# A change to a kernel

A Trainium2 kernel in raw Bass. Each change is traced through the code before it is run; then its result is given, and at the end why.

## The inputs

From the reference program:

~~~python
kernel_name = 'mk_seq_postln_d2_jaxref_r8_8b5587'
~~~

The reference program's inputs, by name, type and shape:

~~~text
L0_attn_x: float32 [16, 256, 128]
L0_attn_Wq: float32 [128, 128]
L0_attn_Wk: float32 [128, 128]
L0_attn_Wv: float32 [128, 128]
L0_attn_Eq: float32 [129, 8]
L0_attn_Ek: float32 [129, 8]
L0_attn_Ev: float32 [129, 8]
L0_ffn_Wqkv: float32 [6, 128, 3072]
L0_ffn_q_scale: float32 [6, 64]
L0_ffn_k_scale: float32 [6, 64]
L0_ffn_Wo: float32 [6, 1024, 128]
L0_ffn_ln_g: float32 [6, 128]
L0_ffn_ln_b: float32 [6, 128]
L0_ffn_W1: float32 [6, 128, 682]
L0_ffn_b1: float32 [6, 682]
L0_ffn_W2: float32 [6, 341, 128]
L0_ffn_b2: float32 [6, 128]
L1_attn_Wqkv: float32 [128, 384]
L1_attn_bqkv: float32 [384]
L1_attn_Wout: float32 [128, 128]
L1_attn_bout: float32 [128]
L1_ffn_gate_w: float32 [128, 8]
L1_ffn_w1: float32 [8, 128, 64]
L1_ffn_b1: float32 [8, 64]
L1_ffn_w2: float32 [8, 64, 128]
L1_ffn_b2: float32 [8, 128]
~~~

## The kernel

This version passes the check below. Parts that the changes do not touch are left out, as marked.

~~~python
from contextlib import ExitStack
import numpy as np
import concourse.bass as bass
from concourse import mybir
F32 = mybir.dt.float32
BF16 = mybir.dt.bfloat16
F32R = mybir.dt.float32r
ALU = mybir.AluOpType
ACT = mybir.ActivationFunctionType
AX = mybir.AxisListType
P = 128
B, S, D = 16, 256, 128
LT = S // P
NT = B * LT
H, HD = 16, 8
# ... lines 16 to 20 left out
NLB = P // LB
NG, GC = 4, P // 4
# ... lines 23 to 28 stand in the diff
NPR = NEXP // 2
EPS = 1e-5
NEG = -1e30
def shape_constants():
# ... lines 33 to 42 left out
    part, channel = p[:, None, None] // GC, p[:, None, None] % GC
    spread = channel == np.arange(4)[None, :, None] * HD + p[None, None, :] % HD
# ... lines 45 to 53 stand in the diff
    freqs = (t[:, None] * inv_freq[None, :]).astype(f)
    freqs = np.concatenate([freqs, freqs], -1)
# ... lines 56 to 77 left out
    at, count = {}, {}
    bank_of = {name: k % banks for k, name in enumerate(orders["loop"])}
    for part, order in orders.items():
        at[part], count[part] = {}, [0] * banks
# ... lines 82 to 89 left out
        r, number = at[part][name]
        return r, (0 if part == "first" else i * loop[r] + first[r]) + number + 1
    return fill, lambda n: [n * c for c in loop]
def build_program(nc, T, out):
    ctx = ExitStack()
    with ctx:
        def sb(stack, name, shape, dt=F32):
            return stack.enter_context(nc.sbuf_tensor(name, shape, dt))
        def sem(name):
            return ctx.enter_context(nc.semaphore(name))
        def dram(name, shape):
            return nc.dram_tensor(name, shape, F32, kind="Internal")
        X = sb(ctx, "X", [P, NT, D])
        XR = sb(ctx, "XR", [P, NT, D])
        ident = sb(ctx, "ident", [P, P])
        ident_bf = sb(ctx, "ident_bf", [P, P], BF16)
# ... lines 106 to 111 left out
        psum = ctx.enter_context(nc.psum_tensor("psum", [P, 8, 512], F32))
        bank = [psum[:, i, :] for i in range(8)]
# ... lines 114 to 118 left out
        with ExitStack() as st:
# ... lines 120 to 127 left out
            VW, YW = 8 * HD, 1 + 24 * HD
# ... lines 129 to 260 left out
            with nc.Block() as block:
# ... lines 262 to 279 left out
                def _(pe):
                    def sequence(part, b):
                        def room(name):
                            r, number = ring_fill(part, b, name)
                            pe.wait_ge(ring_free[r], number)
                            return ring[r], ring_full[r]
                        def out_of(name):
                            r, number = ring_fill(part, b, name)
                            pe.wait_ge(ring_free[r], number + 1)
# ... lines 289 to 330 left out
                        def scores(s, blocks=()):
# ... lines 332 to 336 left out
                            if lt == 0:
                                pe.wait_ge(diag_ok, b * 4 + (hq + 1 if hq < 2 else 4))
# ... lines 339 to 341 left out
                            def contents(mt):
# ... lines 343 to 345 left out
                                for n in range(NLB):
                                    blk = mt * NLB + n
                                    v = lt * P - blk * LB + S - LB
                                    nc.tensor.matmul(o[mt][:, :, n * LB:(n + 1) * LB], eq_tab[:, v:v + P],
                                                     k_blk[:, hs, blk * LB:(blk + 1) * LB], start=False, stop=False,
                                                     skip_group_check=True)
                                    if n == NLB // 2 - 1 and hq > 0:
# ... lines 353 to 359 stand in the diff
                                spread_block(next(blocks, None))
                            if hq == 0:
# ... lines 362 to 449 left out
                        def take(name):
                            r, number = ring_fill(part, b, name)
                            act.wait_ge(ring_full[r], number)
                            return ring[r], ring_free[r]
# ... lines 454 to 481 left out
                        def exps(s):
                            act.wait_ge(bias_ok, b * 8 + s + 1)
                            for h in range(4):
                                last = nc.scalar.activation(
                                    probs[:, s % 2, h, :].rearrange("p (t m) -> p t m", t=LT),
                                    score[s % 2][:, :, h * P:(h + 1) * P], ACT.Exp,
                                    bias=nbias[:, s % 2, h:h + 1], scale=SCALE_A)
                            last.then_inc(exp_done, 1)
# ... lines 490 to 531 left out
                        def take(name):
                            r, number = ring_fill(part, b, name)
                            dve.wait_ge(ring_full[r], number)
                            return ring[r], ring_free[r]
# ... lines 536 to 643 left out
        def layer_norm(tag, residual=None, load=None, keep=None, store=None):
            GT = 8
            with ExitStack() as st:
# ... lines 647 to 656 left out
                with nc.Block() as block:
# ... lines 658 to 705 left out
                    if keep is not None:
                        @block.scalar
                        def _(act):
                            with act.Fori(0, NT // GT) as g:
                                tiles = bass.ds(g * GT, GT)
                                act.wait_ge(normed, (g + 1) * GT)
                                nc.scalar.copy(keep[:, tiles, :], X[:, tiles, :]).then_inc(kept, 1)
        oa_tiles = oa.rearrange("b t k l a h d -> (k l) (b t) (a h d)")
        layer_norm("ln1", residual=XR, load=oa_tiles, keep=XR)
        with ExitStack() as st:
# ... lines 716 to 721 left out
            w1 = sb(st, "b_w1", [P, 2 * FF])
            w2 = sb(st, "b_w2", [P, 3, D])
# ... lines 724 to 751 stand in the diff
            xn = sb(st, "b_xn", [P, 2, LT, D])
            xnT = sb(st, "b_xnT", [P, 2, S])
            gel = sb(st, "b_gel", [P, 2, 3, S])
            hid = sb(st, "b_hid", [P, 2, 3, S])
            c_ld, wa_ld, wf_ld = sem("b_c_ld"), sem("b_wa_ld"), sem("b_wf_ld")
            gains = sem("b_gains")
            x_copied, x_full, hi_done, lo_done = sem("b_x_copied"), sem("b_x_full"), sem("b_hi_done"), sem("b_lo_done")
            w_split = sem("b_w_split")
# ... lines 760 to 769 stand in the diff
                sem("b_x_ffn"), sem("b_st_done"), sem("b_mv_done"), sem("b_var_done"), sem("b_rstd_done"),
# ... lines 771 to 776 left out
            NB = B // 2
            SEQ = 4
            NS = 2 * SEQ
            SLOTS = {"first": range(-4, 0), "loop": range(NS), "last": range(NS)}
            def valid(part, step):
                return {"first": step >= 0, "loop": True, "last": step < NS}[part]
# ... lines 783 to 792 stand in the diff
            ring_count = {part: [0] * NR for part in SLOTS}
            for part in SLOTS:
                for j in SLOTS[part]:
                    fills = slot_fills(part, j)
# ... lines 797 to 801 left out
            RF, RL = ring_count["first"], ring_count["loop"]
            assert all(ring_count["last"][r] == RL[r] - RF[r] for r in range(NR))
# ... lines 804 to 809 stand in the diff
                    for name, t in (("rot_cos", cos0), ("rot_sin", sin0)):
# ... lines 811 to 832 stand in the diff
            ring = [bank[i] for i in (2, 5, 6, 7)]
            fring = bank[6:8]
            NP = NB
            with nc.Block() as block:
# ... lines 837 to 843 stand in the diff
                            sp.dma_start(qk_gain[:, i, :], T[n][bass.ds(l, 1), :].broadcast_to((P, BD))).then_inc(wa_ld, 16)
                        def fetch(b):
# ... lines 846 to 851 stand in the diff
                        w2_d = T["L0_ffn_W2"][l]
                        sp.dma_start(w2[:, 0:2, :], w2_d[0:256, :].rearrange("(k p) c -> p k c", p=P)).then_inc(wf_ld, 16)
                        sp.dma_start(w2[0:FCH[2], 2, :], w2_d[256:FF, :]).then_inc(wf_ld, 16)
                        for part in range(2):
# ... lines 856 to 858 left out
                            sp.dma_start(b1[0:FCH[2], 3 * part + 2:3 * part + 3],
                                         b1_d[256:FF].rearrange("(p k) -> p k", k=1),
                                         allow_slow_non_contiguous=True).then_inc(wf_ld, 16)
# ... lines 862 to 867 stand in the diff
                        for c in range(3):
# ... lines 869 to 873 left out
                            nc.gpsimd.tensor_tensor(w_lo[:, cs], wqkv[:, cs], w_hi[:, cs].bitcast(F32),
                                                    ALU.subtract).then_inc(w_split, 1)
# ... lines 876 to 887 stand in the diff
                                                        rnorm[:, i, :, None].broadcast_to((P, 16, BD)),
# ... lines 889 to 896 left out
                def _(pe):
                    with pe.Fori(0, DEPTH) as l:
                        def room(part, b, name):
                            i, number = ring_fill(part, l, b, name)
                            pe.wait_ge(ring_free[i], number)
                            return ring[i], ring_full[i]
                        def out_of(part, b, name):
                            i, number = ring_fill(part, l, b, name)
                            pe.wait_ge(ring_free[i], number + 1)
# ... lines 906 to 920 left out
                        def project(part, b, s, m, before):
# ... lines 922 to 932 left out
                            if before:
                                pe.wait_ge(t_done, m - 1)
# ... lines 935 to 939 left out
                            by_low(bank[0], 0).then_inc(qk_full, 1)
                            r, full = room(part, b, ("v", s))
                            by_high(r, 2)
# ... lines 943 to 1006 stand in the diff
                            for p in range(4):
# ... lines 1008 to 1010 left out
                            last.then_inc(full, 1)
                        def through_wo(part, b, s):
                            out_of(part, b, ("oT", s))
                            r, full = room(part, b, ("w", s))
                            for p in range(4):
                                last = nc.tensor.matmul(r[:, 0:D], oT[:, p, :], wo[:, 4 * (s % SEQ // 2) + p, :],
                                                        start=(p == 0), stop=(p == 3))
                            last.then_inc(full, 1)
                        def slots(part, b):
                            ok = lambda step: valid(part, step)
                            for j in SLOTS[part]:
# ... lines 1022 to 1029 left out
                                    turn_outputs(part, b, j, m)
                                if ok(j + 1):
# ... lines 1032 to 1044 stand in the diff
                        with pe.Fori(0, NB - 1) as b:
                            slots("loop", b)
# ... lines 1047 to 1050 left out
                        def shift_x(part, i, pair, q):
                            r, full = pair_room(part, i, q, "x")
                            r3 = r[:, 0:S].rearrange("p (t c) -> p t c", t=LT)
                            first = pair * 2 * LT + q * LT
                            half = D // 2
# ... lines 1056 to 1114 left out
                def _(act):
                    with act.Fori(0, DEPTH) as l:
# ... lines 1117 to 1121 left out
                        def take(part, b, name):
                            i, number = ring_fill(part, l, b, name)
                            act.wait_ge(ring_full[i], number)
                            return ring[i], ring_free[i]
                        def turned_x(seq):
# ... lines 1127 to 1129 left out
                            nc.scalar.copy(xT_hi[64:128, 1:S], r[64:128, 0:S - 1]).then_inc(hi_done, 1)
                        def turned_qk(part, b, s):
# ... lines 1132 to 1170 stand in the diff
                                m = (l * NB + b) * NS + j + 1
                                if part == "first" and j == -SEQ:
# ... lines 1173 to 1190 stand in the diff
                        slots("last", NB - 1)
                        def gates(i, q):
# ... lines 1193 to 1216 left out
                def _(dve):
                    for f in (*ring_free, *fr_free):
# ... lines 1219 to 1225 stand in the diff
                        lo, hi = slice(0, BD // 2), slice(BD // 2, BD)
                        nc.vector.tensor_tensor(cosg[:, :, :, :], cos0[:, :, :, :], g2(slice(0, BD)), ALU.mult).then_inc(gains, 1)
                        nc.vector.tensor_tensor(sing[:, :, :, lo], sin0[:, :, :, lo], g2(hi), ALU.mult).then_inc(gains, 1)
                        nc.vector.tensor_tensor(sing[:, :, :, hi], sin0[:, :, :, hi], g2(lo), ALU.mult).then_inc(gains, 1)
                        def take(part, b, name):
                            i, number = ring_fill(part, l, b, name)
                            dve.wait_ge(ring_full[i], number)
                            return ring[i], ring_free[i]
                        def rest_of_x(seq):
                            dve.wait_ge(hi_done, seq + 1)
                            r = bank[0]
                            nc.vector.tensor_tensor(xT_lo[0:64, 0:S], r[0:64, 0:S], xT_hi[0:64, 0:S].bitcast(F32),
                                                    ALU.subtract)
# ... lines 1239 to 1257 stand in the diff
                            tab = lambda g, c, w: g[:, t, :, None, c].broadcast_to((P, 2, 8, w))
                            if two_back:
                                dve.wait_ge(rot_done, m - 2)
                            nc.vector.tensor_tensor(t14, x4, tab(cosg, slice(0, BD), BD), ALU.mult)
# ... lines 1262 to 1297 stand in the diff
                                dve.wait_ge(rs_done, 2 * (m - 1) + half + 1)
                                nc.vector.tensor_tensor(o[:, :, :].rearrange("p (q a) d -> p a q d", a=2)[:, half, :, :],
                                                        r4[:, :, 0:BD],
                                                        rs[:, hs, None].broadcast_to((P, 4, BD)),
                                                        ALU.mult).then_inc(o_done, 1)
                                dve.wait_ge(o_done, 2 * (m - 1) + half + 1)
                                dve.sem_inc(free, 1)
                        def slots(part, b):
                            ok = lambda step: valid(part, step)
                            for j in SLOTS[part]:
                                m = (l * NB + b) * NS + j + 1
# ... lines 1309 to 1322 stand in the diff
                        slots("first", 0)
# ... lines 1324 to 1329 stand in the diff
                            dve.wait_ge(fr_full[q], pair_fill(part, l, i, "x"))
                            nc.vector.memset(pause[:, :], 0.0)
# ... lines 1332 to 1338 left out
                            nc.vector.tensor_scalar(fvar[:, q, :], mv[:, q, :, 1], EPS, None,
                                                    ALU.add).then_inc(var_done, 1)
# ... lines 1341 to 1387 left out
        with ExitStack() as st:
# ... lines 1389 to 1406 left out
            ld = sem("c_ld")
# ... lines 1408 to 1438 left out
            CS = 4 * LT
# ... lines 1440 to 1484 left out
                        def room(name):
                            _, number = misc_fill(part, b, name)
                            pe.wait_ge(misc_free, number)
                            return misc
                        def out_of(name):
                            _, number = misc_fill(part, b, name)
                            pe.wait_ge(misc_free, number + 1)
# ... lines 1492 to 1559 left out
                            r = room(("oT", tile))
# ... lines 1561 to 1563 left out
                            out_of(("oT", tile))
# ... lines 1565 to 1599 left out
                        def take(name):
                            _, number = misc_fill(part, b, name)
                            act.wait_ge(misc_full, number)
# ... lines 1603 to 1614 left out
                        def exps(s, m):
                            act.wait_ge(max_ok, m)
                            for h in range(4):
                                last = nc.scalar.activation(
                                    probs[:, s % 2, h, :].rearrange("p (t m) -> p t m", t=LT),
                                    score[s % 2][:, :, h * P:(h + 1) * P], ACT.Exp, bias=nmax[:, s % 2, h:h + 1])
                            last.then_inc(exp_done, 1)
# ... lines 1622 to 1651 left out
                        def take(name):
                            _, number = misc_fill(part, b, name)
                            dve.wait_ge(misc_full, number)
# ... lines 1655 to 1690 left out
                            take(("oT", tile))
                            nc.vector.tensor_copy(oT[:, :], misc[:, 0:P]).then_inc(misc_free, 1)
                        def residual(tile):
                            take(("w", tile))
                            xt = X[:, bass.ds(b * 2 * LT + tile, 1), :].rearrange("p a c -> p (a c)")
                            nc.vector.tensor_tensor(xt, misc[:, 0:D], xt, ALU.add).then_inc(misc_free, 1)
# ... lines 1697 to 1905 left out
                    def residual(n, q):
                        dve.wait_ge(o_full, n + 1)
                        xt = X[:, bass.ds(n * LT, LT), :].rearrange("p a c -> p (a c)")
                        nc.vector.tensor_tensor(xt, o_b[q][:, 0:LT * D], xt, ALU.add).then_inc(o_out, 1)
# ... lines 1910 to 1941 left out
~~~

## The check

Each version is built for the chip and then run in the instruction-level simulator with its race detector on. The run must end, and the outputs must be finite and agree with the reference within bounds. A version can fail by a data race, a semaphore race, a deadlock, NaN or inf, wrong values, a read of memory that it has not written, or a refusal by the build. The simulator fills memory that was never written with NaN and refuses most reads of bytes that still belong to an earlier tile.

## Change 1, to the kernel above

~~~diff
--- before.py
+++ after.py
@@ -23,6 +23,7 @@
 TABW = NREX - LB + 1
 DEPTH, BH, BD, WIN = 6, 16, 64, 32
 INNER = BH * BD
+QB = P // WIN
 FF = int(D * 4 * 2 / 3)
 FCH = [128, 128, FF - 256]
 NEXP, EH = 8, 64
@@ -45,9 +46,10 @@
     c["sum_q"] = (spread & (part % 2 == 0)).reshape(P, 4 * P).astype(f)
     c["sum_k"] = (spread & (part < 2)).reshape(P, 4 * P).astype(f)
     c["causal"] = np.where(p[None, :] > p[:, None], f(-125), f(0)).astype(f)
-    i, j = p[:, None], p[None, :]
-    c["window_own"] = np.where((j > i) | (i > j + WIN), f(NEG), f(0)).astype(f)
-    c["window_prev"] = np.where(i > np.arange(WIN)[None, :], f(NEG), f(0)).astype(f)
+    i, j = p[:, None] % WIN, np.arange(2 * WIN)[None, :]
+    outside = (j < i) | (j > i + WIN)
+    c["window"] = np.where(outside, f(NEG), f(0)).astype(f)
+    c["window_first"] = np.where(outside | ((p[:, None] < WIN) & (j < WIN)), f(NEG), f(0)).astype(f)
     half = np.arange(0, BD, 2, dtype=f)
     inv_freq = (f(1) / np.power(f(10000), half / f(BD))).astype(f)
     t = np.arange(S, dtype=f)
@@ -353,7 +355,7 @@
                                         spread_block(next(blocks, None))
                             def add_relative_keys(mt):
                                 for h in range(4):
-                                    last = nc.tensor.matmul(o[mt][:, h, :], relk[:, mt, hq * 4 + h, :], ident[:, :],
+                                    last = nc.tensor.matmul(o[mt][:, h, :], relk[:, mt, hq * 4 + h, :], ident[:, :], is_transpose=True,
                                                             start=False, stop=(h == 3), skip_group_check=True)
                                 if mt == LT - 1:
                                     last.then_inc(score_full, 1)
@@ -724,28 +726,24 @@
             b1 = sb(st, "b_b1", [P, 6])
             lng, lnb = sb(st, "b_lng", [P, 1]), sb(st, "b_lnb", [P, 1])
             shift_in, shift_over = sb(st, "b_shift_in", [P, P]), sb(st, "b_shift_over", [P, P])
-            masks0 = sb(st, "b_masks0", [P, P + WIN])
-            own_bf = sb(st, "b_own_bf", [P, P], BF16)
-            prev_bf = sb(st, "b_prev_bf", [P, WIN], BF16)
+            masks0 = sb(st, "b_masks0", [P, LT, 2 * WIN])
+            masks_bf = sb(st, "b_masks_bf", [P, LT, 2 * WIN], BF16)
             sq = sb(st, "b_sq", [P, 2 * 8 * BD])
             ss = sb(st, "b_ss", [P, 2, 16])
             rnorm = sb(st, "b_rnorm", [P, 2, 16])
             t1, t2 = sb(st, "b_t1", [P, 2, 16, BD]), sb(st, "b_t2", [P, 2, 16, BD])
             rot, qk = sb(st, "b_rot", [P, 2, 16, BD]), sb(st, "b_qk", [P, 2, 16, BD])
-            v = sb(st, "b_v", [P, 2 * 4, 8, BD + 1])
+            NV, VR = 4, 4 * (BD + 1)
+            v = sb(st, "b_v", [P, NV, 2, 4, BD + 1])
+            v_win = sb(st, "b_v_win", [P, NV, QB, 4, BD + 1])
             qTs = sb(st, "b_qTs", [P, 4, P])
-            kT = sb(st, "b_kT", [P, LT, 4, P])
-            k_tail = sb(st, "b_k_tail", [P, 4, 2, WIN])
-            m_own, m_prev = sb(st, "b_m_own", [P, 8]), sb(st, "b_m_prev", [WIN, 8])
-            pr = sb(st, "b_pr", [P, 2, 8, P])
-            pp0 = sb(st, "b_pp0", [WIN, 8, WIN])
-            pp = sb(st, "b_pp", [WIN, 8, P])
-            prT = sb(st, "b_prT", [P, 8, P])
-            ppT = sb(st, "b_ppT", [P, 8, WIN])
+            kT = sb(st, "b_kT", [P, 4, WIN + S])
+            m_own = sb(st, "b_m_own", [P, 2, 4])
+            pr = sb(st, "b_pr", [P, 2, 4, 2, 2 * WIN])
+            prT = sb(st, "b_prT", [P, 4, P])
             rs = sb(st, "b_rs", [P, 8])
             o = sb(st, "b_o", [P, 8, BD])
             oT = sb(st, "b_oT", [P, 4, P])
-            w_out = sb(st, "b_w_out", [P, D])
             st6 = sb(st, "b_st6", [P, 2, LT, 6])
             mv = sb(st, "b_mv", [P, 2, LT, 2])
             fvar, frstd = sb(st, "b_fvar", [P, 2, LT]), sb(st, "b_frstd", [P, 2, LT])
@@ -760,10 +758,11 @@
             qk_full, sq_done, ss_done = sem("b_qk_full"), sem("b_sq_done"), sem("b_ss_done")
             floor_done, rn_done, t_done, rot_done, qk_done = (
                 sem("b_floor_done"), sem("b_rn_done"), sem("b_t_done"), sem("b_rot_done"), sem("b_qk_done"))
-            sc_full, mo_done, mp_done, mx_done, sub_done, exp_done = (
-                sem("b_sc_full"), sem("b_mo_done"), sem("b_mp_done"), sem("b_mx_done"), sem("b_sub_done"),
-                sem("b_exp_done"))
-            rs_done, o_done, x_attn = sem("b_rs_done"), sem("b_o_done"), sem("b_x_attn")
+            sc_full, mo_done, sub_done, exp_done = (sem("b_sc_full"), sem("b_mo_done"), sem("b_sub_done"),
+                                                    sem("b_exp_done"))
+            v_done, win_ld = sem("b_v_done"), [sem(f"b_win_ld{i}") for i in range(NV)]
+            rs_done, o_done, pv_done, attn_done = (sem("b_rs_done"), sem("b_o_done"), sem("b_pv_done"),
+                                                   sem("b_attn_done"))
             ring_full = [sem(f"b_ring_full{i}") for i in range(4)]
             ring_free = [sem(f"b_ring_free{i}") for i in range(4)]
             x_ffn, st_done, mv_done, var_done, rstd_done, xn_done = (
@@ -783,10 +782,8 @@
             def x_follows(part, j):
                 return part != "last" and j % SEQ == SEQ - 1
             def slot_fills(part, j):
-                fills = [("q", j + 2), ("k", j + 2), ("v", j + 4), ("oT", j)]
-                probs = [("p0", j + 1), ("p1", j + 1)]
-                fills += probs + [("prev", j + 2)] if j % 2 else [("pp", j + 1)] + probs
-                fills += [("w", j), ("o0", j + 1), ("o1", j + 1)]
+                fills = [("q", j + 2), ("k", j + 2), ("v", j + 4), ("oT", j), ("p", j + 1), ("w", j), ("o0", j + 1),
+                         ("o1", j + 1)]
                 return [f if valid(part, f[1]) else None for f in fills]
             NR = 4
             ring_at = {part: {} for part in SLOTS}
@@ -804,6 +801,9 @@
             def ring_fill(part, l, b, name):
                 i, number = ring_at[part][name]
                 return i, l * (NB * RL[i]) + (0 if part == "first" else b * RL[i] + RF[i]) + (number + 1)
+            WIN_DMAS = (8, 10)
+            def windows_loaded(engine, s, seqs):
+                engine.wait_ge(win_ld[s % NV], seqs * (16 * WIN_DMAS[s % 2]))
             with nc.Block() as block:
                 @block.sync
                 def _(sp):
@@ -811,22 +811,21 @@
                         sp.dma_start(t[:, :, :, :].rearrange("p t a d -> p (t a d)"), T[name]).then_inc(c_ld, 16)
                     sp.dma_start(shift_in[:, :], T["shift_in"]).then_inc(c_ld, 16)
                     sp.dma_start(shift_over[:, :], T["shift_over"]).then_inc(c_ld, 16)
-                    sp.dma_start(masks0[:, 0:P], T["window_own"]).then_inc(c_ld, 16)
-                    sp.dma_start(masks0[:, P:P + WIN], T["window_prev"]).then_inc(c_ld, 16)
+                    sp.dma_start(masks0[:, 0, :], T["window_first"]).then_inc(c_ld, 16)
+                    sp.dma_start(masks0[:, 1, :], T["window"]).then_inc(c_ld, 16)
                     sp.wait_ge(c_ld, 96)
                 @block.gpsimd
                 def _(pool):
-                    nc.gpsimd.memset(v[:, :, :, :], 1.0)
-                    nc.gpsimd.memset(k_tail[:, :, :, :], 0.0)
-                    nc.gpsimd.memset(pp[:, :, :], 0.0)
+                    nc.gpsimd.memset(v[:, :, :, :, :], 1.0)
+                    nc.gpsimd.memset(v_win[:, :, :, :, :], 0.0)
+                    nc.gpsimd.memset(kT[:, :, 0:WIN], 0.0)
                     nc.gpsimd.memset(hid[:, :, 2, :], 1.0)
                 @block.vector
                 def _(dve):
                     for part in (xT_hi, xT_lo):
                         nc.vector.memset(part[64:128, 0:1].bitcast(F32), 0.0)
                     dve.wait_ge(c_ld, 96)
-                    nc.vector.tensor_copy(own_bf[:, :], masks0[:, 0:P])
-                    nc.vector.tensor_copy(prev_bf[:, :], masks0[:, P:P + WIN])
+                    nc.vector.tensor_copy(masks_bf[:, :, :], masks0[:, :, :])
             def pair_fill(part, l, i, kind):
                 in_part = {"first": {"x": 1, "xT": 2}, "loop": {"x": 3, "xT": 4, "out": 5}, "last": {"out": 3}}[part]
                 return l * (3 * NB) + (0 if part == "first" else i * 3) + in_part[kind]
@@ -837,7 +836,7 @@
                 @block.sync
                 def _(sp):
                     with sp.Fori(0, DEPTH) as l:
-                        sp.wait_ge(x_attn, l * B * SEQ + 1)
+                        sp.wait_ge(attn_done, l + 1)
                         sp.dma_start(wqkv[:, :], wqkv_d[l]).then_inc(wa_ld, 16)
                         sp.dma_start(wo[:, :, :], wo_d[l].rearrange("(k p) c -> p k c", p=P)).then_inc(wa_ld, 16)
                         for i, n in enumerate(("L0_ffn_q_scale", "L0_ffn_k_scale")):
@@ -846,6 +845,20 @@
                             sp.wait_ge(x_ffn, l * B + b + 1)
                             sp.wait_ge(x_full, l * B + b + 1)
                             sp.dma_start(xcur[:, :, :], X[:, bass.ds(b * LT, LT), :]).then_inc(x_copied, 16)
+                        def windows(b):
+                            for s in range(SEQ):
+                                m = (l * B + b) * SEQ + s + 1
+                                sp.wait_ge(v_done, m)
+                                sp.wait_ge(pv_done, m)
+                                for j in range(2):
+                                    rows = slice(64 * j, 64 * j + WIN), slice(64 * j + WIN, 64 * j + 2 * WIN)
+                                    if s % 2:
+                                        sp.dma_start(v_win[rows[0], s, 0, :, :], v[P - WIN:P, s - 1, j, :, :]
+                                                     ).then_inc(win_ld[s], 16)
+                                    sp.dma_start(v_win[rows[1], s, 0, :, :], v[0:WIN, s, j, :, :]).then_inc(win_ld[s], 16)
+                                    for c in range(1, QB):
+                                        sp.dma_start(v_win[64 * j:64 * j + 64, s, c, :, :],
+                                                     v[WIN * (c - 1):WIN * (c + 1), s, j, :, :]).then_inc(win_ld[s], 16)
                         fetch(0)
                         sp.wait_ge(x_ffn, l * B + B)
                         sp.dma_start(w1[:, :], T["L0_ffn_W1"][l]).then_inc(wf_ld, 16)
@@ -862,6 +875,10 @@
                         sp.dma_start(w2[FCH[2]:FCH[2] + 1, 2, :], T["L0_ffn_b2"][bass.ds(l, 1), :]).then_inc(wf_ld, 16)
                         with sp.Fori(1, B) as b:
                             fetch(b)
+                            windows(b - 1)
+                        windows(B - 1)
+                    for s in range(SEQ):
+                        windows_loaded(sp, s, DEPTH * B)
                 @block.gpsimd
                 def _(pool):
                     with pool.Fori(0, DEPTH) as l:
@@ -876,12 +893,12 @@
                         with pool.Fori(0, B) as b:
                             for s in range(SEQ):
                                 m, i = (l * B + b) * SEQ + s + 1, s % 2
+                                pool.wait_ge(t_done, m)
+                                nc.gpsimd.tensor_tensor(rot[:, i, :, :], t1[:, i, :, :], t2[:, i, :, :],
+                                                        ALU.add).then_inc(rot_done, 1)
                                 pool.wait_ge(floor_done, m)
                                 nc.gpsimd.tensor_tensor(rnorm[:, i, :], ss[:, i, :], neghalf[:, :],
                                                         ALU.pow).then_inc(rn_done, 1)
-                                pool.wait_ge(t_done, m)
-                                nc.gpsimd.tensor_tensor(rot[:, i, :, :], t1[:, i, :, :], t2[:, i, :, :],
-                                                        ALU.add).then_inc(rot_done, 1)
                                 pool.wait_ge(rot_done, m)
                                 pool.wait_ge(rn_done, m)
                                 nc.gpsimd.tensor_tensor(qk[:, i, :, :], rot[:, i, :, :],
@@ -943,64 +960,43 @@
                             by_low(r, 2).then_inc(full, 1)
                         def turn_probs(part, b, s, m):
                             pe.wait_ge(exp_done, m)
-                            if s % 2:
-                                r, full = room(part, b, ("pp", s))
-                                nc.tensor.matmul(r[:, 0:WIN], pp[:, 0, :], ident[0:WIN, 0:WIN], start=True, stop=True)
-                                for h in range(1, 8):
-                                    last = nc.tensor.transpose(r[:, h * WIN:(h + 1) * WIN], pp[:, h, :],
-                                                               ident[0:WIN, 0:WIN])
-                                last.then_inc(full, 1)
-                            for half in range(2):
-                                r, full = room(part, b, (f"p{half}", s))
-                                for h in range(4):
-                                    last = nc.tensor.transpose(r[:, h * P:(h + 1) * P], pr[:, s % 2, 4 * half + h, :],
-                                                               ident[:, :])
-                                last.then_inc(full, 1)
+                            r, full = room(part, b, ("p", s))
+                            for p in range(4):
+                                last = nc.tensor.transpose(r[:, p * P:(p + 1) * P],
+                                                           pr[:, s % 2, p, :, :].rearrange("p a j -> p (a j)"),
+                                                           ident[:, :])
+                            last.then_inc(full, 1)
                         def scores(part, b, s):
                             t = s % 2
                             out_of(part, b, ("q", s))
                             out_of(part, b, ("k", s))
                             for j in range(2):
-                                nc.tensor.matmul(bank[3 + j].rearrange("p (h j) -> p h j", h=4), ident_bf[:, :],
-                                                 own_bf[:, None, :].broadcast_to((P, 4, P)),
+                                nc.tensor.matmul(bank[3 + j][:, 0:8 * WIN].rearrange("p (h j) -> p h j", h=4),
+                                                 ident_bf[:, :], masks_bf[:, t:t + 1, :].broadcast_to((P, 4, 2 * WIN)),
                                                  start=True, stop=False, skip_group_check=True)
                             for p in range(4):
-                                for j in range(2):
-                                    at = slice(64 * j, 64 * j + 64)
-                                    last = nc.tensor.matmul(bank[3 + j][:, p * P:(p + 1) * P], qTs[at, p, :],
-                                                            kT[at, t, p, :], start=False, stop=(p == 3),
-                                                            skip_group_check=True)
+                                for c in range(QB):
+                                    for j in range(2):
+                                        at, qs = slice(64 * j, 64 * j + 64), slice(WIN * c, WIN * (c + 1))
+                                        keys = slice(t * P + WIN * c, t * P + WIN * (c + 2))
+                                        last = nc.tensor.matmul(bank[3 + j][qs, p * 2 * WIN:(p + 1) * 2 * WIN],
+                                                                qTs[at, p, qs], kT[at, p, keys],
+                                                                start=False, stop=(p == 3), skip_group_check=True)
                             last.then_inc(sc_full, 1)
-                            if t:
-                                r, full = room(part, b, ("prev", s))
-                                sc = r[:, 0:8 * WIN].rearrange("p (a q j) -> p q a j", a=2, q=4)
-                                nc.tensor.matmul(r[:, 0:8 * WIN].rearrange("p (h j) -> p h j", h=8), ident_bf[:, :],
-                                                 prev_bf[:, None, :].broadcast_to((P, 8, WIN)),
-                                                 start=True, stop=False, skip_group_check=True)
-                                for p in range(4):
-                                    last = nc.tensor.matmul(sc[:, p, :, :], qTs[:, p, :], k_tail[:, p, :, :],
-                                                            start=False, stop=(p == 3), skip_group_check=True)
-                                last.then_inc(full, 1)
-                        def outputs(part, b, s):
-                            t = s % 2
-                            for half in range(2):
-                                out_of(part, b, (f"p{half}", s))
-                                if t and not half:
-                                    out_of(part, b, ("pp", s))
-                                r, full = room(part, b, (f"o{half}", s))
-                                for h in range(4):
-                                    hh = 4 * half + h
-                                    c = slice(h * (BD + 1), (h + 1) * (BD + 1))
-                                    last = nc.tensor.matmul(r[:, c], prT[:, hh, :], v[:, s % NS, 2 * h + half, :],
-                                                            start=(h == 0), stop=(h == 3 and not t),
-                                                            skip_group_check=True)
-                                if t:
-                                    for h in range(4):
-                                        hh = 4 * half + h
-                                        c = slice(h * (BD + 1), (h + 1) * (BD + 1))
-                                        last = nc.tensor.matmul(r[0:WIN, c], ppT[:, hh, :], v[:, (s - 1) % NS, 2 * h + half, :],
-                                                                start=False, stop=(h == 3), skip_group_check=True)
-                                last.then_inc(full, 1)
+                        def outputs_wait(part, b, s):
+                            out_of(part, b, ("p", s))
+                            windows_loaded(pe, s, l * B + 2 * b + s // SEQ + 1)
+                            return [room(part, b, (f"o{j}", s)) for j in range(2)]
+                        def outputs(s, r):
+                            for p in range(4):
+                                for c in range(QB):
+                                    for j in range(2):
+                                        at, qs = slice(64 * j, 64 * j + 64), slice(WIN * c, WIN * (c + 1))
+                                        last = nc.tensor.matmul(r[j][0][qs, p * (BD + 1):(p + 1) * (BD + 1)],
+                                                                prT[at, p, qs], v_win[at, s % NV, c, p, :],
+                                                                start=(p == 0), stop=(p == 3), skip_group_check=True)
+                                        if p == 3 and c == QB - 1:
+                                            last.then_inc(r[j][1], 1)
                         def turn_outputs(part, b, s, m):
                             pe.wait_ge(o_done, 2 * m)
                             r, full = room(part, b, ("oT", s))
@@ -1032,13 +1028,15 @@
                                     turn_probs(part, b, j + 1, m + 1)
                                 if ok(j + 2):
                                     scores(part, b, j + 2)
+                                if ok(j + 1):
+                                    r = outputs_wait(part, b, j + 1)
                                 if ok(j):
                                     through_wo(part, b, j)
                                 if x_follows(part, j):
                                     pe.wait_ge(t_done, m + 4)
                                     turn_x(l * B + 2 * b + (j + 5) // SEQ)
                                 if ok(j + 1):
-                                    outputs(part, b, j + 1)
+                                    outputs(j + 1, r)
                         pe.wait_ge(wa_ld, (l + 1) * 16 * N_WA)
                         pe.wait_ge(w_split, (l + 1) * 6)
                         slots("first", 0)
@@ -1132,39 +1130,33 @@
                             r, free = take(part, b, ("q", s))
                             nc.scalar.copy(qTs[:, :, :], r.rearrange("p (a i) -> p a i", a=4)).then_inc(free, 1)
                             r, free = take(part, b, ("k", s))
-                            k4 = r.rearrange("p (a i) -> p a i", a=4)
-                            if s % 2 == 0:
-                                for j in range(2):
-                                    at = slice(64 * j, 64 * j + 64)
-                                    nc.scalar.copy(k_tail[at, :, j, :], k4[at, :, P - WIN:P])
-                            nc.scalar.copy(kT[:, s % 2, :, :], k4).then_inc(free, 1)
+                            nc.scalar.copy(kT[:, :, WIN + s % 2 * P:WIN + s % 2 * P + P],
+                                           r.rearrange("p (a i) -> p a i", a=4)).then_inc(free, 1)
                         def squares(m, before):
                             act.wait_ge(qk_full, m)
                             if before:
                                 act.wait_ge(ss_done, m - 1)
                             nc.scalar.activation(sq[:, :], psum[:, 0:2, :].rearrange("p a c -> p (a c)"),
                                                  ACT.Square).then_inc(sq_done, 1)
+                        def values(part, b, s, m):
+                            r, free = take(part, b, ("v", s))
+                            if valid(part, s - NV):
+                                for used in (s, s + 1) if s % 2 == 0 else (s,):
+                                    windows_loaded(act, used, l * B + 2 * b + s // SEQ)
+                            nc.scalar.copy(v[:, s % NV, :, :, 0:BD],
+                                           r.rearrange("p (a j d) -> p j a d", a=4, j=2)).then_inc(v_done, 1)
+                            act.wait_ge(v_done, m)
+                            act.sem_inc(free, 1)
                         def turned_probs(part, b, s):
-                            if s % 2:
-                                r, free = take(part, b, ("pp", s))
-                                nc.scalar.copy(ppT[:, :, :], r[:, 0:8 * WIN].rearrange("p (h i) -> p h i", h=8)
-                                               ).then_inc(free, 1)
-                            for half in range(2):
-                                r, free = take(part, b, (f"p{half}", s))
-                                nc.scalar.copy(prT[:, 4 * half:4 * half + 4, :],
-                                               r.rearrange("p (h i) -> p h i", h=4)).then_inc(free, 1)
+                            r, free = take(part, b, ("p", s))
+                            nc.scalar.copy(prT[:, :, :], r.rearrange("p (a i) -> p a i", a=4)).then_inc(free, 1)
                         def turned_outputs(part, b, s):
                             r, free = take(part, b, ("oT", s))
                             nc.scalar.copy(oT[:, :, :], r.rearrange("p (a i) -> p a i", a=4)).then_inc(free, 1)
-                        def through_wo(part, b, s, m):
-                            r, free = take(part, b, ("w", s))
-                            act.wait_ge(x_attn, m)
-                            nc.scalar.copy(w_out[:, :], r[:, 0:D]).then_inc(free, 1)
                         def exps(s, m):
                             act.wait_ge(sub_done, m)
-                            if s % 2:
-                                nc.scalar.activation(pp[:, :, P - WIN:P], pp0[:, :, :], ACT.Exp)
-                            nc.scalar.activation(pr[:, s % 2, :, :], pr[:, s % 2, :, :], ACT.Exp).then_inc(exp_done, 1)
+                            p2 = pr[:, s % 2, :, :, :].rearrange("p a j k -> p (a j k)")
+                            nc.scalar.activation(p2, p2, ACT.Exp).then_inc(exp_done, 1)
                         def slots(part, b):
                             ok = lambda step: valid(part, step)
                             for j in SLOTS[part]:
@@ -1173,18 +1165,17 @@
                                     turned_x(l * B)
                                 if ok(j + 2):
                                     turned_qk(part, b, j + 2)
+                                if ok(j + 1):
+                                    exps(j + 1, m + 1)
                                 if ok(j + 4):
                                     squares(m + 4, before=ok(j + 3))
+                                    values(part, b, j + 4, m + 4)
                                 if ok(j):
                                     turned_outputs(part, b, j)
                                 if ok(j + 1):
                                     turned_probs(part, b, j + 1)
-                                if ok(j):
-                                    through_wo(part, b, j, m)
                                 if x_follows(part, j):
                                     turned_x(l * B + 2 * b + (j + 5) // SEQ)
-                                if ok(j + 2):
-                                    exps(j + 2, m + 2)
                         slots("first", 0)
                         with act.Fori(0, NB - 1) as b:
                             slots("loop", b)
@@ -1219,7 +1210,8 @@
                         dve.sem_inc(f, 1)
                     dve.sem_inc(x_full, 1)
                     dve.sem_inc(x_ffn, B)
-                    dve.sem_inc(x_attn, 1)
+                    dve.sem_inc(pv_done, NV)
+                    dve.sem_inc(attn_done, 1)
                     with dve.Fori(0, DEPTH) as l:
                         dve.wait_ge(wa_ld, (l + 1) * 16 * N_WA)
                         g2 = lambda c: qk_gain[:, None, :, c].broadcast_to((P, LT, 2, BD if c == slice(0, BD) else BD // 2))
@@ -1239,19 +1231,9 @@
                             nc.vector.tensor_tensor(xT_lo[64:128, 1:S], r[64:128, 0:S - 1],
                                                     xT_hi[64:128, 1:S].bitcast(F32),
                                                     ALU.subtract).then_inc(lo_done, 1)
-                        def values(part, b, s):
-                            r, free = take(part, b, ("v", s))
-                            nc.vector.tensor_copy(v[:, s % NS, :, 0:BD],
-                                           r.rearrange("p (h d) -> p h d", h=8)).then_inc(free, 1)
                         def rotate(part, s, m):
                             t, two_back = s % 2, valid(part, s - 2)
                             dve.wait_ge(sq_done, m)
-                            if two_back:
-                                dve.wait_ge(rn_done, m - 2)
-                            nc.vector.tensor_reduce(ss[:, t, :], sq[:, :].rearrange("p (h d) -> p h d", d=BD), AX.X,
-                                                    ALU.add).then_inc(ss_done, 1)
-                            dve.wait_ge(ss_done, m)
-                            nc.vector.tensor_scalar(ss[:, t, :], ss[:, t, :], 1e-24, None, ALU.max).then_inc(floor_done, 1)
                             x4 = psum[:, 0:2, :].rearrange("p a (h d) -> p a h d", d=BD)
                             t14 = t1[:, t, :, :].rearrange("p (a h) d -> p a h d", a=2)
                             t24 = t2[:, t, :, :].rearrange("p (a h) d -> p a h d", a=2)
@@ -1262,36 +1244,29 @@
                             nc.vector.tensor_tensor(t24[:, :, :, lo], x4[:, :, :, hi], tab(sing, lo, BD // 2), ALU.mult)
                             nc.vector.tensor_tensor(t24[:, :, :, hi], x4[:, :, :, lo], tab(sing, hi, BD // 2),
                                                     ALU.mult).then_inc(t_done, 1)
-                        def less_maxima(part, b, s, m):
-                            t = s % 2
-                            odd = (l * NB + b) * (NS // 2) + s // 2 + 1
+                            if two_back:
+                                dve.wait_ge(rn_done, m - 2)
+                            nc.vector.tensor_reduce(ss[:, t, :], sq[:, :].rearrange("p (h d) -> p h d", d=BD), AX.X,
+                                                    ALU.add).then_inc(ss_done, 1)
+                            dve.wait_ge(ss_done, m)
+                            nc.vector.tensor_scalar(ss[:, t, :], ss[:, t, :], 1e-24, None, ALU.max).then_inc(floor_done, 1)
+                        def less_maxima(s, m):
                             dve.wait_ge(sc_full, m)
-                            own = psum[:, 3:5, :].rearrange("p a (h j) -> p (a h) j", h=4)
-                            nc.vector.tensor_reduce(m_own[:, :], own, AX.X, ALU.max).then_inc(mo_done, 1)
-                            if t:
-                                r, free = take(part, b, ("prev", s))
-                                prev = r[0:WIN, 0:8 * WIN].rearrange("p (h j) -> p h j", h=8)
-                                nc.vector.tensor_reduce(m_prev[:, :], prev, AX.X, ALU.max).then_inc(mp_done, 1)
-                                dve.wait_ge(mo_done, m)
-                                dve.wait_ge(mp_done, odd)
-                                nc.vector.tensor_tensor(m_own[0:WIN, :], m_own[0:WIN, :], m_prev[:, :],
-                                                        ALU.max).then_inc(mx_done, 1)
-                                dve.wait_ge(mx_done, odd)
-                                nc.vector.tensor_tensor(pp0[:, :, :], prev,
-                                                        m_own[0:WIN, :, None].broadcast_to((WIN, 8, WIN)),
-                                                        ALU.subtract).then_inc(free, 1)
-                            else:
-                                dve.wait_ge(mo_done, m)
-                            nc.vector.tensor_tensor(pr[:, t, :, :], own, m_own[:, :, None].broadcast_to((P, 8, P)),
+                            own = psum[:, 3:5, 0:8 * WIN].rearrange("p a (h j) -> p a h j", h=4)
+                            nc.vector.tensor_reduce(m_own[:, :, :], own, AX.X, ALU.max).then_inc(mo_done, 1)
+                            dve.wait_ge(mo_done, m)
+                            nc.vector.tensor_tensor(pr[:, s % 2, :, :, :].rearrange("p h a j -> p a h j"), own,
+                                                    m_own[:, :, :, None].broadcast_to((P, 2, 4, 2 * WIN)),
                                                     ALU.subtract).then_inc(sub_done, 1)
-                        def residual(part, b, s, m):
-                            i, number = ring_fill(part, l, b, ("w", s))
-                            dve.wait_ge(ring_free[i], number + 1)
+                        def residual(part, b, s):
+                            r, free = take(part, b, ("w", s))
                             xt = X[:, bass.ds(b * 2 * LT + s // SEQ * LT + s % 2, 1), :].rearrange("p a c -> p (a c)")
-                            nc.vector.tensor_tensor(xt, w_out[:, :], xt, ALU.add).then_inc(x_attn, 1)
+                            nc.vector.tensor_tensor(xt, r[:, 0:D], xt, ALU.add).then_inc(free, 1)
                         def normalise(part, b, s, m):
                             for half in range(2):
                                 r, free = take(part, b, (f"o{half}", s))
+                                if half:
+                                    dve.sem_inc(pv_done, 1)
                                 r4 = r[:, 0:4 * (BD + 1)].rearrange("p (h d) -> p h d", h=4)
                                 hs = slice(4 * half, 4 * half + 4)
                                 nc.vector.reciprocal(rs[:, hs], r4[:, :, BD]).then_inc(rs_done, 1)
@@ -1309,14 +1284,13 @@
                                 if part == "first" and j == -SEQ:
                                     rest_of_x(l * B)
                                 if ok(j + 4):
-                                    values(part, b, j + 4)
                                     rotate(part, j + 4, m + 4)
-                                if ok(j + 2):
-                                    less_maxima(part, b, j + 2, m + 2)
+                                if ok(j):
+                                    residual(part, b, j)
                                 if x_follows(part, j):
                                     rest_of_x(l * B + 2 * b + (j + 5) // SEQ)
-                                if ok(j):
-                                    residual(part, b, j, m)
+                                if ok(j + 2):
+                                    less_maxima(j + 2, m + 2)
                                 if ok(j + 1):
                                     normalise(part, b, j + 1, m + 1)
                         dve.wait_ge(gains, l * 3 + 3)
@@ -1324,6 +1298,7 @@
                         with dve.Fori(0, NB - 1) as b:
                             slots("loop", b)
                         slots("last", NB - 1)
+                        dve.sem_inc(attn_done, 1)
                         def norm_x(part, i, pair, q):
                             n = l * NP + pair
                             xs = fring[q][:, 0:S].rearrange("p (t c) -> p t c", t=LT)
~~~

### Trace

1. Hunks in order.
 - `QB = 4`; the masks become [128, 64] `window` and `window_first`.
 - `add_relative_keys` gains `is_transpose=True` (PSUM `o[mt]`, `relk`, `ident`).
 - Buffers: `v` has 4 slots; `v_win` is new; `kT` is [P, 4, 288]; `pr` and `prT` are smaller; the `pp*`, `k_tail` and `w_out` buffers go.
 - Semaphores: `v_done`, `win_ld[4]`, `pv_done`, `attn_done` come; `mp_done`, `mx_done`, `x_attn` go.
 - `slot_fills` has 8 fixed names.
 - SP gets `windows(b)`; Pool does `rot` before `rnorm`.
 - PE: scores and outputs run in 64-row by 32-column pieces.
 - ACT takes over `values`, moves `exps`, loses `through_wo`.
 - DVE: `rotate` reordered, `residual` reads PSUM.

2. Masks. Query i, key offset j-32 from the chunk start. The old rule bars a key after the query and a distance above 32. The new `(j < i) | (j > i + WIN)` is the same. `window_first` also bars j<32 for partitions below 32, where tile 0 has no past. `t:t+1` picks `window_first` for even steps. Six DMAs still make `c_ld` 96.

3. `is_transpose=True` with `start=False`. Does it still add? The Trainium skill's PSUM page says a transpose of 1- or 2-byte elements never accumulates and clears the bank's bits, but it restricts that to narrow elements and says an fp32 transpose does set the bits. `ident` is F32 by `sb`'s default and `o` is an F32 view by context. `relk`'s declaration is left out. With fp32 operands the product `relk.T @ ident` is a plain transpose, and adding it to the bits already set gives the old value. An explicit statement that fp32 transposes add on trn2 is absent, so this stays a residual risk.

4. `kT` bytes. Tile t is copied to 32+128t..160+128t; Pool zeroes 0..31. Keys for t=0, c=0 are 0..64, for c=3 are 96..160; for t=1, c=3 are 224..288, the end of the buffer. Can ACT overwrite a tile that the previous scores read? `turned_qk(j+2)` waits on a ring fill that PE transposes after `scores(j+1)` in its queue; matmuls complete in program order, so the earlier reads are over.

5. Scores. The mask matmul has `start=True` on columns 0..255 of all four quadrants, in banks 3 and 4. Pieces follow with `start=False`, so they add. Row tile 0 writes only bank 3, row tile 64 only bank 4; the skill's collision of two row tiles in one bank does not arise. Column starts 0, 32, 64, 96 are legal.

6. Outputs. For p=0 each chunk c issues `start=True` on its own quadrant, clearing the bank's bits there. For p=1..3 the columns p*65.. are still clear and get overwritten. The columns are disjoint, and all 260 columns by 128 partitions are written. `o0` and `o1` sit in different ring banks if the left-out assignment cycles through the four banks in order; the fill list places them at positions 6 and 7. Each `full` rises on that bank's last piece.

7. Layout of heads. `pr` is [p, a, 64] with a the bank; the transpose puts a*64+j on partitions, so `prT[at]` is head parity j. `v` is stored "p j a d", and `v_win` rows 64j..64j+63 hold 64 keys. c=0: previous tail, then own rows 0..31; c=1: own 0..63; c=3: own 64..127. This matches the keys. The `normalise` split "(q a)" agrees. Even slots keep Pool's zeros in the barred rows, and their probabilities are exp of about -1e30, zero. The ones column travels in the DMA.

8. Counts. Even step: 2*(1+3)=8 DMAs; odd: 2*(2+3)=10. `WIN_DMAS` is (8, 10). For sequence 0, step 0, PE waits 128; sequence 1 waits 256. Could sequence 1's DMAs satisfy sequence 0's wait? They need `pv_done >= m`, which starts at 4 and rises after step m-4's outputs; PE waited for the full 128 before those. Every waited value is therefore a completed group.

9. Reuse of `v`. Slot 0 at step 4: ACT waits `win_ld[0]` and `win_ld[1]` for one sequence, since odd step 1 reads slot 0's tail. Slot 1 waits only its own. In the first part of layer l>0 there is no wait; PE waited those loads before the last outputs, and ACT's later `oT` and FFN takes follow PE. SP reads only after `v_done >= m`.

10. Deadlock through SP. `fetch(b)` now precedes `windows(b-1)`. fetch(1) needs sequence 0's x turned, done at slot -4; windows(0) follows. PE slot -1 waits window 0 before turning x for sequence 1, whose fetch(1) has passed. fetch(2) needs that turn, then windows(1) starts, needed first by `values` in slot 4 and `outputs_wait(4)` in slot 3. `turn_x` in slot 3 needs only fetch(2), behind windows(0). The last windows(B-1) has no fetch before it. The exact increment of `x_full` is left out.

11. Engine cycle, slot j. ACT `exps(j+1)` needs `sub_done` from DVE slot j-1. `values(j+4)` needs windows j and j+1, whose `v_done` came in slots j-4 and j-3. DVE `residual(j)` needs PE's `through_wo(j)`, behind `outputs_wait(j+1)`, which needs ACT's `turned_probs(j+1)`; that needs no later DVE work. No cycle is visible.

12. Removed waits. `x_attn` ordered `w_out`; now `residual` frees the ring entry. Where step s+2 updates the same X tile as s (`s % SEQ` below 2), its `w` fill waits on `ring_free` including s's release, so the read follows. `attn_done` rises after the last `w` was taken, so PE has finished with `wo`, and Pool with `wqkv`, since PE waited for `w_split` before its slots.

13. `rotate`. Banks 0 and 1 are read after `sq_done`, then `t_done` releases them; the reduce reads only `sq`, and ACT's next squares wait on `ss_done`. Pool's swapped order keeps both waits before `qk`. Bank 3/4 reuse: PE waited `exp_done(m+1)`, after the subtraction.

14. Fill totals: first `q` 2, last 6, loop 8; `v` 4 and 4; `p`, `o0`, `o1` 1 and 7; `oT`, `w` 0 and 8. The assertion holds. Space falls: `v_win` adds 16,640 bytes, while `v` gives 8,320, `pr` 4,096, `pp` 4,096, `prT` 2,048, and the rest covers the remainder.

15. Forecast: no certain fault appears. The riskiest new access is the DMA traffic from `v` to `v_win`, closed by `windows_loaded(...)` on PE and ACT with `pv_done`; the accumulating fp32 transpose is the main remaining doubt, and would show as wrong values or a refusal. A pass is expected.

Verdict before the run: it passes the check (chance of passing: 75 in 100).

### Result

The version passed the check. It also gave the right result on a Trainium2 chip.

## Why change 1 passed

A near version failed with a semaphore race:

~~~text
SemaphoreRace: PE (I-3400) waits for semaphore $164 b_win_ld >= 128, which can be met by SP (I-2863) (incremented it to 16), SP (I-2864) (incremented it to 32), SP (I-2865) (incremented it to 48), SP (I-2866) (incremented it to 64), SP (I-2867) (incremented it to 80), SP (I-2868) (incremented it to 96), SP (I-2869) (incremented it to 112), SP (I-2870) (incremented it to 128) and also by SP (I-2892) (incremented it to 384), SP (I-2893) (incremented it to 400), SP (I-2894) (incremented it to 416), SP (I-2898) (incremented it to 432), SP (I-2899) (incremented it to 448), SP (I-2900) (incremented it to 464), SP (I-2901) (incremented it to 480), SP (I-2902) (incremented it to 496): on hardware th [cut]
~~~

From that version to this one (the hunks that bear on the fault; 5 others are left out):

~~~diff
--- before.py
+++ after.py
@@ -761,6 +761,7 @@
             sc_full, mo_done, sub_done, exp_done = (sem("b_sc_full"), sem("b_mo_done"), sem("b_sub_done"),
                                                     sem("b_exp_done"))
-            v_done, win_ld = sem("b_v_done"), sem("b_win_ld")
-            rs_done, o_done = sem("b_rs_done"), sem("b_o_done")
+            v_done, win_ld = sem("b_v_done"), [sem(f"b_win_ld{i}") for i in range(NV)]
+            rs_done, o_done, pv_done, attn_done = (sem("b_rs_done"), sem("b_o_done"), sem("b_pv_done"),
+                                                   sem("b_attn_done"))
             ring_full = [sem(f"b_ring_full{i}") for i in range(4)]
             ring_free = [sem(f"b_ring_free{i}") for i in range(4)]
@@ -802,6 +803,6 @@
                 return i, l * (NB * RL[i]) + (0 if part == "first" else b * RL[i] + RF[i]) + (number + 1)
             WIN_DMAS = (8, 10)
-            def windows_loaded(m, s):
-                return (m - 1 - s % 2) * (8 * sum(WIN_DMAS)) + 16 * (WIN_DMAS[0] + s % 2 * WIN_DMAS[1])
+            def windows_loaded(engine, s, seqs):
+                engine.wait_ge(win_ld[s % NV], seqs * (16 * WIN_DMAS[s % 2]))
             with nc.Block() as block:
                 @block.sync
@@ -846,19 +846,18 @@
                             sp.wait_ge(x_full, l * B + b + 1)
                             sp.dma_start(xcur[:, :, :], X[:, bass.ds(b * LT, LT), :]).then_inc(x_copied, 16)
-                        def windows(b, reused):
+                        def windows(b):
                             for s in range(SEQ):
                                 m = (l * B + b) * SEQ + s + 1
                                 sp.wait_ge(v_done, m)
-                                if reused:
-                                    sp.wait_ge(o_done, 2 * (m - NV))
+                                sp.wait_ge(pv_done, m)
                                 for j in range(2):
                                     rows = slice(64 * j, 64 * j + WIN), slice(64 * j + WIN, 64 * j + 2 * WIN)
                                     if s % 2:
                                         sp.dma_start(v_win[rows[0], s, 0, :, :], v[P - WIN:P, s - 1, j, :, :]
-                                                     ).then_inc(win_ld, 16)
-                                    sp.dma_start(v_win[rows[1], s, 0, :, :], v[0:WIN, s, j, :, :]).then_inc(win_ld, 16)
+                                                     ).then_inc(win_ld[s], 16)
+                                    sp.dma_start(v_win[rows[1], s, 0, :, :], v[0:WIN, s, j, :, :]).then_inc(win_ld[s], 16)
                                     for c in range(1, QB):
                                         sp.dma_start(v_win[64 * j:64 * j + 64, s, c, :, :],
-                                                     v[WIN * (c - 1):WIN * (c + 1), s, j, :, :]).then_inc(win_ld, 16)
+                                                     v[WIN * (c - 1):WIN * (c + 1), s, j, :, :]).then_inc(win_ld[s], 16)
                         fetch(0)
                         sp.wait_ge(x_ffn, l * B + B)
@@ -986,8 +984,9 @@
                                                                 start=False, stop=(p == 3), skip_group_check=True)
                             last.then_inc(sc_full, 1)
-                        def outputs(part, b, s, m):
+                        def outputs_wait(part, b, s):
                             out_of(part, b, ("p", s))
-                            pe.wait_ge(win_ld, windows_loaded(m, s))
-                            r = [room(part, b, (f"o{j}", s)) for j in range(2)]
+                            windows_loaded(pe, s, l * B + 2 * b + s // SEQ + 1)
+                            return [room(part, b, (f"o{j}", s)) for j in range(2)]
+                        def outputs(s, r):
                             for p in range(4):
                                 for c in range(QB):
@@ -1141,5 +1142,6 @@
                             r, free = take(part, b, ("v", s))
                             if valid(part, s - NV):
-                                act.wait_ge(win_ld, windows_loaded(m - NV + 1, s + 1))
+                                for used in (s, s + 1) if s % 2 == 0 else (s,):
+                                    windows_loaded(act, used, l * B + 2 * b + s // SEQ)
                             nc.scalar.copy(v[:, s % NV, :, :, 0:BD],
                                            r.rearrange("p (a j d) -> p j a d", a=4, j=2)).then_inc(v_done, 1)
@@ -1209,4 +1211,6 @@
                     dve.sem_inc(x_full, 1)
                     dve.sem_inc(x_ffn, B)
+                    dve.sem_inc(pv_done, NV)
+                    dve.sem_inc(attn_done, 1)
                     with dve.Fori(0, DEPTH) as l:
                         dve.wait_ge(wa_ld, (l + 1) * 16 * N_WA)
@@ -1262,4 +1266,6 @@
                             for half in range(2):
                                 r, free = take(part, b, (f"o{half}", s))
+                                if half:
+                                    dve.sem_inc(pv_done, 1)
                                 r4 = r[:, 0:4 * (BD + 1)].rearrange("p (h d) -> p h d", h=4)
                                 hs = slice(4 * half, 4 * half + 4)
~~~

The easiest place to break is PE's read of `v_win` after the copies of `windows(b)`. SP issues 8 copies for an even step and 10 for an odd one, and steps 0 to 3 can all be in flight.

The near version counted them on one `b_win_ld`. Its totals after steps 0, 1, 2 and 3 are 128, 288, 416 and 576. The message says PE's wait `>= 128` can be met by the eight step 0 copies (I-2863 to I-2870), but also by eight copies that raise the count to 384 through 496, which by count belong to steps 2 and 3. Two DMAs through one queue are not ordered in completion, and the Trainium skill's DMA page says two in flight on one semaphore can fill each other's count. That page and the message give the rule.

Here `win_ld` is one semaphore per slot, waited at `seqs * (16 * WIN_DMAS[s % 2])`. The next group on it cannot issue before `sp.wait_ge(pv_done, m)`. `pv_done` starts at `NV` and rises once `o1` of a step is full, so `m` means step m-4's outputs are over, and PE had waited for that slot's whole group before them. No later increment can stand in for an earlier one. ACT's `windows_loaded(act, used, ...)` uses the same counts before it overwrites `v`.

The trace in hindsight. Step 8 decided it, with the right cause: 128 and 256 on slot 0 and the `pv_done` gate.

False: step 14, "the rest covers the remainder": 8,320 + 4,096 + 4,096 + 2,048 = 18,560, already above the 16,640 added. Step 10, "`turn_x` in slot 3 needs only `fetch(2)`": the printed `pe.wait_ge(t_done, m + 4)` also stands before it.

Steps 4, 6, 10 and 12 lean on left-out lines (PE's turning of q and k, ring assignment, `x_full`'s increments). Step 3's doubt over the accumulating `is_transpose=True` is settled for this kernel by the right result on the simulator and, separately, on the chip.

To carry over. When loads for several buffer slots are issued ahead, check that each waited count can be reached only by its own group: one semaphore per slot, with the next group on it ordered after the wait for the full count, or after all the increments which that wait counts.
